# A change to a kernel

A Trainium2 kernel in raw Bass. Each change is traced through the code before it is run; then its result is given, and at the end why.

## The inputs

From the reference program:

~~~python
kernel_name = 'mk_seq_postln_d1_jaxref_r8_0a2040'
~~~

The reference program's inputs, by name, type and shape:

~~~text
L0_attn_x: float32 [8, 512, 128]
L0_attn_wq: float32 [128, 128]
L0_attn_w_down: float32 [128, 64]
L0_attn_wk_up: float32 [64, 128]
L0_attn_wv_up: float32 [64, 128]
L0_attn_wo: float32 [128, 128]
L0_ffn_norm_weight: float32 [128]
L0_ffn_router_w: float32 [8, 128]
L0_ffn_sw1: float32 [128, 512]
L0_ffn_sb1: float32 [512]
L0_ffn_sw2: float32 [512, 128]
L0_ffn_sb2: float32 [128]
L0_ffn_ew1: float32 [8, 128, 512]
L0_ffn_eb1: float32 [8, 512]
L0_ffn_ew2: float32 [8, 512, 128]
L0_ffn_eb2: float32 [8, 128]
~~~

## The kernel

This version passes the check below. Parts that the changes do not touch are left out, as marked.

~~~python
from contextlib import ExitStack
import numpy as np
import concourse.bass as bass
from concourse import mybir
F32 = mybir.dt.float32
BF16 = mybir.dt.bfloat16
F32R = mybir.dt.float32r
U32 = mybir.dt.uint32
ACT = mybir.ActivationFunctionType
ALU = mybir.AluOpType
AXIS_X = mybir.AxisListType.X
P = 128
N_HEAD = 16
PAGE = 32
ROPE_THETA = 10000.0
TOPK = 2
LN_EPS = 1e-5
RMS_EPS = 1e-8
TOPK_EPS = 1e-6
HALF = 64
PARTS = 3
TERMS = [(0, 1), (1, 0), (0, 0), (2, 0), (0, 2), (1, 1)]
COPIES = [[slice(0, 5, 2), slice(1, 6, 4), slice(3, 4)], [slice(1, 4), slice(0, 6, 5), slice(4, 5)]]
MASK_BIG = -1.0e38
class Engine:
    def __init__(self, engine):
        self.engine, self.past = engine, {}
    def wait_ge(self, sem, value):
        if value > self.past.get(sem.name, 0):
            self.past[sem.name] = value
            self.engine.wait_ge(sem, value)
def due(starts, step, offset=0):
    of = lambda b: offset if isinstance(offset, int) else offset[max(0, b + 3 - len(starts))]
    return [b for b, first in starts.items() if first + of(b) == step]
def build(nc, x, xT_in, wq2, w_downT, wkv_up, wo, norm_weight, router_wT, sw1, sw2, sb2, b1T_in,
          ew1, ew2, eb2, rope_cos, rope_sin, stack_rows, identb_in, ident_in,
          before_in, prior_in, region_in, thresholds_in, upto_in, tile_index_in, token_in, out):
    B, T, E = x.shape
    L = w_downT.shape[0]
    D = E // N_HEAD
    NE, _, H = ew1.shape
    assert E == P and D == 8 and T == 512
    QT = T // P
    NT = B * QT
    HT = H // P
    NP = N_HEAD // 2
    GH = 4
    NG = N_HEAD // GH
    PPB = P // PAGE
    N_MASK = QT * (PPB - 1)
    ROWS_CONST = PARTS + N_MASK
    ROW_TERM = PARTS
    ROW_MASK = ROW_TERM + D * len(TERMS)
    DEPTH = ROW_MASK + N_MASK
    assert DEPTH <= HALF
    SCALE = 1.0 / float(np.sqrt(D))
    VW = 32
    PAIR = 2 * D
    SLOTS = 10
    LAG = 34
    NSTACK = 3
    FT = 2 * P
    ROWS = NT * P + FT
    N_TILES = NT * P * TOPK // FT + NE - 1
    MAX_E_TILES = NT * P // FT
    NPROB = 12
    N_SHARED = NT // 2
    FINAL = [(b, b + 2) for b in range(0, B - 2, 2)] + [(B - 2, B - 1), (B - 1, B)]
    ROW_W = E + 4
    GROUPS = B * NG
    PER_B = NG * SLOTS
    PER_H = PER_B // 2
    STEPS = GROUPS * SLOTS + LAG + 10
    PROJECT = [{b: PER_B * b - (63 if b else 51) for b in range(B)}, {b: PER_B * b - (63 if b else 90) for b in range(B)}]
    FOLD = PROJECT[1][0] + 6
    FIRST = FOLD
    LOADS = [{b: PER_B * b - (23 if b else 32) for b in range(B)}, {b: PER_B * b - (23 if b else 51) for b in range(B)}]
    TOKENS = {b: PER_B * b + 64 for b in range(B)}
    WEIGHTS = {f: PER_B * 7 + (4 if f < 3 else 24 if f in (3, NE) else 44) for f in range(NE + 1)}
    MAXIMA = {(b, half): PER_B * b + PER_H * (half + 1) for b in range(B) for half in range(2)}
    VALUES = {b: PER_B * b + 12 for b in range(B)}
    FINISH = {b: PER_B * (b + 2) for b in range(B)}
    SPLIT = {f: STEPS + 7 * f + (2 if f else -6) for f in range(NE + 1)}
    SHARED = {m: STEPS + 7 * m for m in range(N_SHARED)}
    PLAIN, COS, SWAPPED, SIN = (0, 12), (2, 14), (2, 15), (4, 17)
    ROPE, HIGH, REST1, MID, LOW, STORE = (5, 19), (8, 23), (10, 25), (11, 26), (12, 27), (18, 38)
    HEADS, SHARES_OF = ((4, 4, 0), (6, 6, 1)), (8, 8, 2)
    ATTN_T, ATTN_T_OUT, WO, ADD = (14, 14, 5), (16, 16, 6), (24, 24, 12), (26, 26, 13)
    STATS, AGGR, NORM, XN = ((27, 27, 14), (28, 28, 14)), (30, 30, 15), (46, 46, 16), (55, 55, 17)
    XN_T, XN_T_OUT, XN_LO = (66, 60, 40), (68, 61, 41), (84, 66, 43)
    ROUTER, GATE, TOKEN = (76, 66, 47), (77, 67, 48), (73, 62, 45)
    SIGMOID, ABOVE, EQUAL = ((83, 68, 49), (84, 68, 49)), (85, 69, 50), (86, 69, 50)
    TIES, SUM, ORDER, CHOOSE = (87, 70, 51), (89, 70, 51), (90, 71, 52), (91, 71, 52)
    PICK, SHARES, RANK = ((92, 72, 53), (93, 72, 53)), ((94, 73, 54), (95, 73, 54)), (96, 74, 55)
    AHEAD, ROWS_OF, ROW, META = (98, 75, 56), ((102, 76, 57), (103, 76, 57)), (104, 77, 58), (105, 77, 58)
    SCATTER = [(106 + 2 * n, 80 + 4 * n, 59 + 2 * n) for n in range(TOPK * QT)]
    PLAN = FINISH[B - 1] + META[2] + 1
    LAST = SHARED[N_SHARED - 1] + 10
# ... lines 99 to 139 left out
    with ctx:
        def sb(name, shape, dt=F32, side="left"):
            return ctx.enter_context(nc.sbuf_tensor(name, shape, dt, side=side))
        def sem(name):
            return ctx.enter_context(nc.semaphore(name))
        psum = ctx.enter_context(nc.psum_tensor("psum", [P, 8, 512], F32))
        EXP_BANKS, MAX_BANKS, PV_BANK, MISC_BANKS = (0, 1, 2), (3, 4), 5, (6, 7)
        x_tok = sb("x_tok", [P, NT, E])
        ident = sb("ident", [P, P])
# ... lines 149 to 166 left out
        minus_half = sb("minus_half", [P, 2 * QT])
        before = sb("before", [P, NE, NE], BF16)
        W = H + HT * E
        Q_WORDS = K_WORDS = NP * T // 2
        S_WORDS = Q_WORDS + K_WORDS
        recycled = sb("recycled", [P, max(2 * S_WORDS, (NE + 1) * W)])
        w_sb = recycled[:, 0:(NE + 1) * W].rearrange("p (f w) -> p f w", w=W)
        FIRST_FFNS = S_WORDS // W
# ... lines 175 to 197 left out
        def asb(name, shape, dt=F32):
            return att.enter_context(nc.sbuf_tensor(name, shape, dt))
# ... lines 200 to 206 left out
        V_BLOCK = GH * VW + PAIR
# ... lines 208 to 242 left out
        f_stats = sb("f_stats", [P, 2, QT, 6])
        f_moments = sb("f_moments", [P, NT, 2])
        f_rstd = sb("f_rstd", [P, NT])
        f_shift = sb("f_shift", [P, NT])
        y_pair = recycled[:, 0:B * TOPK * QT * E].rearrange("p (b k q e) -> p b k q e", b=B, k=TOPK, q=QT)
        scr_qk = nc.dram_tensor("scr_qk", [B, 2, 2, len(TERMS), HALF, T], BF16, kind="Internal").ap()
        xs_dram = nc.dram_tensor("xs_dram", [NE * ROWS + FT, ROW_W], F32, kind="Internal").ap()
        ys_dram = nc.dram_tensor("ys_dram", [TOPK * NT * P + 3 * FT, E], F32, kind="Internal").ap()
        scr_m = nc.dram_tensor("scr_m", [B, 2, PARTS * N_HEAD // 2, T], BF16, kind="Internal").ap()
# ... lines 252 to 270 left out
        s_route, s_rows = sem("route"), sem("rows")
        s_scatter = [sem(f"scatter{i}") for i in range(3)]
        s_whi, s_wlo = sem("w_hi"), sem("w_lo")
        s_plan, s_table = sem("plan"), sem("table")
        s_regend, s_pad, s_padtile, s_token = sem("region_end"), sem("pad"), sem("pad_tile"), sem("token")
        s_spill = sem("spill")
        s_xs = [sem(f"xs_in{i}") for i in range(3)]
        s_ys = [sem(f"ys_out{i}") for i in range(3)]
        s_turn, s_xhi, s_xlo, s_w1, s_w2 = (sem(n) for n in ("x_turned", "x_hi", "x_lo", "w1", "w2"))
        s_hid, s_g, s_o, s_y = sem("hid"), sem("g"), sem("o"), sem("y")
        s_meta, s_ready = sem("y_meta"), sem("y_ready")
        s_bias, s_ysum, s_comb = sem("bias"), sem("y_sum"), sem("combined")
        s_yin = [sem(f"y_in{b}") for b in range(B)]
        s_fvar, s_frstd, s_final, s_out = sem("f_var"), sem("f_rstd"), sem("final"), sem("out")
        pe, act, dve, pool, sp = (Engine(e) for e in (nc.tensor, nc.scalar, nc.vector, nc.gpsimd, nc.sync))
        N_LATE = 16 * 14
        N_ROWS = 16 * 6
        N_STORE = 16 * 2 * PARTS
        def pool_did(*key):
            return s_pool, pooled[key] + 1
        def first_did(job, s):
            return s_first, 4 * (1 - s) + ("rope", "rest1", "mid", "low").index(job) + 1
        def spare_bank(key):
            return psum[:, MISC_BANKS[spare[key] % 2], :]
        def full(key):
            return s_full[spare[key] % 2], spare[key] // 2 + 1
        def freed(key):
            return s_free[spare[key] % 2], spare[key] // 2 + 1
        def bank_before(key):
            return s_free[spare[key] % 2], spare[key] // 2
        def load_of(b, half):
            return 16 * (6, 4)[half] * (b // NSTACK + 1)
        def maxima_of(b, half):
            return 32 * (2 * (b // NSTACK) + half + 1)
        def probs_at(G, s):
            return (G * SLOTS + s) % NPROB
        PV_PIECES = [(0, 0, 2 * P), (0, 2 * P, T), (1, P, 5 * P // 2), (1, 5 * P // 2, T), (3, 3 * P, T), (2, 2 * P, T)]
        def pv_of_slot(G, s):
            return 6 * G + (2 if s < GH else 5 if s < 2 * GH else 6)
        def exp_plan(g, s):
            if s < GH:
                return [(g * GH + (s ^ 1), 0, 0)]
            if s < 2 * GH:
                return [(g * GH + (s - GH ^ 1), 1, 0), (g * GH + (s - GH ^ 1), 3, 3 * P)]
            return [(g * GH + (2 * GH + 1 - s) + 2 * i, 2, 2 * P * i) for i in range(2)]
        def max_plan(g, s):
            if s < GH:
                return [(g * GH + s, 3, 0)]
            if s < 2 * GH:
                return [(g * GH + s - GH, 2, 0), (g * GH + s - GH, 0, 3 * P)]
            return [(g * GH + (s - 2 * GH) + 2 * i, 1, 2 * P * i) for i in range(2)]
        def scores_at(step):
            return (*divmod(step - LAG, SLOTS), *divmod(step, SLOTS))
        pair_of = lambda m: slice(2 * m, 2 * m + 2)
        rows_of = lambda dram, first: dram[bass.ds(first, FT), :].rearrange("(j p) e -> p j e", p=P)
        def after_attention(engine):
            engine.wait_ge(*full(("rank", B - 1)))
            engine.wait_ge(*freed(("router", B - 1)))
            engine.wait_ge(s_rows, B)
            engine.wait_ge(*pool_did("xn_lo", B - 1))
            engine.wait_ge(s_outT, GROUPS // 2)
        def sync_program():
            dma = nc.sync.dma_start
            def load_xT(b):
                dma(xT[b % NSTACK][:, :], xT_in[b]).then_inc(s_xT[b % NSTACK], 16)
            def place_rows(i):
                bf = lambda s, first, n: (stack_rows[s, first:first + n, :].bitcast(BF16).unsqueeze(1)
                                          .broadcast_to([n, NP, T]))
                for hp in range(2):
                    r = HALF * hp
                    dma(k_stack[i][r:r + PARTS, :, :], bf(1, 0, PARTS)).then_inc(s_rows_in[i], 16)
                    dma(k_stack[i][r + ROW_MASK:r + DEPTH, :, :], bf(1, PARTS, N_MASK)).then_inc(s_rows_in[i], 16)
                    dma(q_stack[i][r + ROW_MASK:r + DEPTH, :, :], bf(0, PARTS, N_MASK)).then_inc(s_rows_in[i], 16)
            def load_first_rows(b):
                i = b % NSTACK
                if b >= NSTACK:
                    sp.wait_ge(s_exp_full, PER_B * (b - NSTACK + 1))
                for hp in range(2):
                    dma(q_stack[i][HALF * hp:HALF * hp + PARTS, :, :],
                        stack_rows[0, 0:PARTS, :].bitcast(BF16).unsqueeze(1).broadcast_to([PARTS, NP, T])
                        ).then_inc(s_stack[0][i], 16)
            def load_stack(b, s, half):
                i = b % NSTACK
                heads = slice(half * NP // 2, (half + 1) * NP // 2)
                sp.wait_ge(s_store[s], N_STORE * (b + 1))
                for hp in range(2):
                    r = HALF * hp + ROW_TERM
                    dma((q_stack, k_stack)[s][i][r:r + D * len(TERMS), heads, :],
                        scr_qk[b, s, hp].rearrange("n (d j) t -> (n d) j t", d=D)[:, heads, :]
                        ).then_inc(s_stack[half][i], 16)
            def load_weights(f):
                w1, w2 = (sw1, sw2) if f == 0 else (ew1[f - 1], ew2[f - 1])
                dma(w_sb[:, f, 0:H], w1).then_inc(s_weights, 16)
                dma(w_sb[:, f, H:W].rearrange("p (t o) -> p t o", o=E),
                    w2.rearrange("(t p) o -> p t o", p=P)).then_inc(s_weights, 16)
# ... lines 366 to 374 left out
            for step in range(FIRST, LAST):
                for b, half in due(MAXIMA, step, 3):
                    sp.wait_ge(*freed(("maxima", b, half)))
                    dma(scr_m[b, half], mT[half][:, :]).then_inc(s_mst[half], 16)
                    sp.wait_ge(s_mst[half], 16 * (b + 1))
                    sp.wait_ge(s_max, PER_B * b + PER_H * (half + 1))
                    for hp in range(2):
                        dma(q_stack[b % NSTACK][HALF * hp:HALF * hp + PARTS, 4 * half:4 * half + 4, :],
                            scr_m[b, half].rearrange("(c j h) t -> h c j t", c=PARTS, h=2)[hp]
                            ).then_inc(s_mld[b % NSTACK], 16)
                for s in range(2):
                    for b in due(PROJECT[s], step, STORE[s]):
                        for c, job in enumerate(("high", "mid", "low")):
                            if c == 0:
                                sp.wait_ge(s_high[s], b + 1)
                            else:
                                sp.wait_ge(*pool_did(job, b, s) if b else first_did(job, s))
                            for hp in range(2):
                                rows = slice(HALF * hp, HALF * (hp + 1))
# ... lines 394 to 403 left out
                for b in due(VALUES, step, 2):
                    if b + NSTACK < B:
                        sp.wait_ge(*full(("values", b)))
                        load_xT(b + NSTACK)
                if step == LOADS[0][0] + 1:
                    place_rows(1)
                    load_xT(2)
                if step == PER_H + 5:
                    dma(ident[:, :], ident_in).then_inc(s_late, 16)
                    for dst, src in ((wo_sb[:, :], wo), (nw_col[:, :], norm_weight.rearrange("(p a) -> p a", a=1)),
                                     (rwT_raw[:, :], router_wT), (b1T[:, :], b1T_in),
# ... lines 415 to 427 left out
                for f, first in WEIGHTS.items():
                    if step == first:
                        sp.wait_ge(s_exp_full, PER_B * (B - 1 if FIRST_FFNS <= f < 2 * FIRST_FFNS else B - 2))
                        load_weights(f)
            sp.wait_ge(s_padtile, 1)
            dma(rows_of(xs_dram, NE * ROWS), pad[:, :, :]).then_inc(s_pad, 16)
            sp.wait_ge(s_regend, 1)
            for e_ in range(NE):
                first = nc.sync.value_load(region_end[0:1, e_:e_ + 1], min_val=0, max_val=NE * ROWS - FT)
                dma(rows_of(xs_dram, first), pad[:, :, :]).then_inc(s_pad, 16)
            after_attention(sp)
            for u in range(N_TILES):
                sp.wait_ge(s_table, 1)
                row = nc.sync.value_load(table[0:1, 1, u:u + 1], min_val=0, max_val=NE * ROWS)
                sp.wait_ge(s_pad, 16 * (NE + 1))
                for i in range(3):
                    sp.wait_ge(s_scatter[i], 16 * TOPK * QT * len(range(i, B, 3)))
                sp.wait_ge(s_turn, u - 2)
                sp.wait_ge(s_meta, 5 * (u - 2))
                dma(x_in[u % 3][:, :, :], rows_of(xs_dram, row)).then_inc(s_xs[u % 3], 16)
            for r in range(3):
                sp.wait_ge(s_ys[r], 16 * 2 * len(range(r, N_TILES, 3)))
            sp.wait_ge(s_o, N_SHARED + N_TILES)
            sp.wait_ge(s_w2, N_TILES)
            sp.wait_ge(s_wlo, NE + 1)
            for b in range(B):
                for k in range(TOPK):
                    first = k * NT * P + b * T
                    dma(y_pair[:, b, k, :, :],
                        ys_dram[first:first + T, :].rearrange("(q p) e -> p q e", p=P)).then_inc(s_yin[b], 16)
            out_v = out.rearrange("b (q p) e -> b p q e", p=P)
            for b in range(B):
                sp.wait_ge(s_final, QT * (b + 1))
                dma(out_v[b], x_tok[:, b * QT:(b + 1) * QT, :]).then_inc(s_out, 16)
            sp.wait_ge(s_out, 16 * B)
        def tensor_program():
            mm, turn = nc.tensor.matmul, nc.tensor.transpose
            def exp_scores(G, s, i):
                b, g = divmod(G, NG)
                n = G * SLOTS + s
                plan = exp_plan(g, s)
                if i < len(plan):
                    h, kt, at = plan[i]
                    j, hp = divmod(h, 2)
                    rows = slice(HALF * hp, HALF * hp + DEPTH)
# ... lines 473 to 514 left out
            def hidden(n, w, xh, xl):
                for i in range(2):
                    bank = psum[:, (2 * n + i) % 4, :]
                    pe.wait_ge(s_g, 2 * (n - 2) + i + 1)
                    for c in range(2):
                        at = slice((2 * i + c) * P, (2 * i + c + 1) * P)
                        dst = bank[:, c * FT:(c + 1) * FT]
                        mm(dst, w[:, 0, at], xh, start=True, stop=False)
                        mm(dst, w[:, 0, at], xl, start=False, stop=False)
                        ins = mm(dst, w[:, 1, at], xh, start=False, stop=True)
                    ins.then_inc(s_hid, 1)
            def project_out(n, w2):
                bank = psum[:, 4 + n % 2, :]
                pe.wait_ge(s_g, 2 * n + 2)
                pe.wait_ge(s_y, n - 1)
                for j in range(2):
                    for t4 in range(HT):
                        ins = mm(bank[:, j * P:(j + 1) * P], g_f[n % 2][:, t4, j * P:(j + 1) * P], w2[:, t4, :],
                                 start=(t4 == 0), stop=(t4 == HT - 1))
                ins.then_inc(s_o, 1)
# ... lines 535 to 646 left out
            for i in range(-1, N_TILES + 1):
                if i + 1 < N_TILES:
                    u = i + 1
                    bank = psum[:, 6 + u % 2, :]
                    pe.wait_ge(s_xs[u % 3], 16 * (u // 3 + 1))
                    pe.wait_ge(s_xlo, u - 1)
                    turn(bank[:, 0:P], x_in[u % 3][:, 0, 0:E], ident[:, :])
                    turn(bank[:, P:2 * P], x_in[u % 3][:, 1, 0:E], ident[:, :]).then_inc(s_turn, 1)
                if 0 <= i < N_TILES:
                    pe.wait_ge(s_xlo, i + 1)
                    pe.wait_ge(s_w1, i + 1)
                    hidden(N_SHARED + i, w1_cur[i % 2], x_hi[i % 2][:, :], x_lo[i % 2][:, :])
                if 0 <= i - 1:
                    pe.wait_ge(s_w2, i)
                    project_out(N_SHARED + i - 1, w2_cur[(i - 1) % 2])
        def scalar_program():
            activate = nc.scalar.activation
            def relu(n, bias):
                for t4 in range(HT):
                    k, c = divmod(t4, 2)
                    act.wait_ge(s_hid, 2 * n + k + 1)
                    act.wait_ge(s_o, n - 1)
                    ins = activate(g_f[n % 2][:, t4, :], psum[:, (2 * n + k) % 4, c * FT:(c + 1) * FT],
                                   ACT.Relu, bias=bias(t4))
                    if c == 1:
                        ins.then_inc(s_g, 1)
            for step in range(FIRST, LAST):
                X, sx, M, s = scores_at(step)
# ... lines 675 to 681 left out
                if sx == 4 and 1 <= X <= GROUPS and X % 2 == 0:
                    b, a = divmod(X // 2 - 1, 2)
                    act.wait_ge(s_pv, 6 * X)
                    if b >= 1:
                        act.wait_ge(*full(("heads", b - 1, 1)))
                    activate(outT[:, a, :], psum[:, PV_BANK, :], ACT.Copy).then_inc(s_outT, 1)
                for b, half in due(MAXIMA, step, 3):
                    act.wait_ge(*full(("maxima", b, half)))
# ... lines 690 to 704 left out
                for s_ in range(2):
                    for b in due(PROJECT[s_], step, SIN[s_]):
                        if b == 0:
                            continue
                        act.wait_ge(*full(("swapped", b, s_)))
                        act.wait_ge(*pool_did("rest1", b - 1, s_) if b != 1 else first_did("rest1", s_))
                        activate(turned[s_][:, :], spare_bank(("swapped", b, s_)), ACT.Copy
                                 ).then_inc(freed(("swapped", b, s_))[0], 1)
                    for b in due(PROJECT[s_], step, HIGH[s_]):
                        act.wait_ge(*pool_did("rope", b, s_) if b else first_did("rope", s_))
                        act.wait_ge(s_store[s_], N_STORE * b)
                        activate(parts[s_][:, 0, :], turned[s_][:, :], ACT.Copy).then_inc(s_high[s_], 1)
                for b in due(FINISH, step, ATTN_T_OUT):
                    act.wait_ge(*full(("attnT", b)))
                    if b >= 1:
                        act.wait_ge(*full(("wo", b - 1)))
                    activate(attnT[:, :], spare_bank(("attnT", b)), ACT.Copy).then_inc(freed(("attnT", b))[0], 1)
                for b in due(FINISH, step, XN_T_OUT):
                    act.wait_ge(*full(("xnT", b)))
# ... lines 724 to 728 left out
                for b in due(FINISH, step, TOKEN):
                    act.wait_ge(s_late, N_LATE)
                    act.wait_ge(s_scatter[b % 3], 16 * TOPK * QT * (b // 3))
                    activate(xn[b % 3][:, :, E + 1], token[:, b * QT:(b + 1) * QT], ACT.Copy).then_inc(s_token, 1)
                for b in due(FINISH, step, GATE):
                    act.wait_ge(*full(("router", b)))
# ... lines 735 to 739 left out
                for f in due(SPLIT, step):
# ... lines 741 to 745 left out
                    for s_ in range(2):
                        act.wait_ge(s_store[s_], N_STORE * B)
                    activate(w1_split[:, f, 0, :], w_sb[:, f, 0:H], ACT.Copy, scale=nw_col[:, 0:1]).then_inc(s_whi, 1)
                for m in due(SHARED, step, 1):
                    relu(m, lambda t4: b1T[:, t4:t4 + 1])
            after_attention(act)
            act.wait_ge(s_table, 1)
            for i in range(-1, N_TILES):
                if i + 1 < N_TILES:
                    u = i + 1
                    act.wait_ge(s_turn, u + 1)
                    act.wait_ge(s_hid, 2 * (N_SHARED + u - 1))
                    activate(x_hi[u % 2][:, :], psum[:, 6 + u % 2, 0:FT], ACT.Copy).then_inc(s_xhi, 1)
                if 0 <= i:
                    expert = nc.scalar.value_load(table[0:1, 0, i:i + 1], min_val=0, max_val=NE - 1)
                    relu(N_SHARED + i, lambda t4: b1T[:, bass.ds((expert + 1) * HT + t4, 1)])
            for b in range(B):
                act.wait_ge(s_frstd, 2 * [first <= b < last for first, last in FINAL].index(True) + 2)
                for t in range(b * QT, (b + 1) * QT):
                    activate(x_tok[:, t, :], x_tok[:, t, :], ACT.Identity, bias=f_shift[:, t:t + 1],
                             scale=f_rstd[:, t:t + 1]).then_inc(s_final, 1)
        def vector_program():
            v = nc.vector
            def plan_tiles():
                dve.wait_ge(*pool_did("xn_lo", B - 1))
                dve.wait_ge(s_outT, GROUPS // 2)
                dve.wait_ge(*freed(("rank", B - 1)))
                v.tensor_copy(region_end[:, :], filled[:, :]).then_inc(s_regend, 1)
                v.tensor_tensor(cum[:, :], filled[:, :], region[:, :], ALU.subtract).then_inc(s_plan, 1)
                dve.wait_ge(s_plan, 1)
                v.tensor_tensor(over[:, :, :], cum[:, :].unsqueeze(2).broadcast_to([P, NE, MAX_E_TILES]),
                                thresholds[:, :, :], ALU.is_gt).then_inc(s_plan, 1)
                dve.wait_ge(s_plan, 2)
                v.tensor_reduce(n_tiles[:, :], over[:, :, :], AXIS_X, ALU.add).then_inc(s_plan, 1)
                dve.wait_ge(s_plan, 3)
                v.tensor_tensor(cum_all[:, :, :], n_tiles[:, :].unsqueeze(1).broadcast_to([P, NE, NE]),
                                upto[:, :, :], ALU.mult).then_inc(s_plan, 1)
                dve.wait_ge(s_plan, 4)
                v.tensor_reduce(cum[:, :], cum_all[:, :, :], AXIS_X, ALU.add).then_inc(s_plan, 1)
                per_tile = lambda a: a[:, :].unsqueeze(1).broadcast_to([P, N_TILES, NE])
                dve.wait_ge(s_plan, 5)
                v.tensor_tensor(passed[:, :, :], tile_index[:, :, :], per_tile(cum), ALU.is_ge).then_inc(s_plan, 1)
                dve.wait_ge(s_plan, 6)
                v.tensor_tensor(passed_n[:, :, :], passed[:, :, :], per_tile(n_tiles), ALU.mult).then_inc(s_plan, 1)
                dve.wait_ge(s_plan, 7)
                v.tensor_reduce(t_before[:, :], passed_n[:, :, :], AXIS_X, ALU.add).then_inc(s_plan, 1)
                v.tensor_reduce(t_expert[:, :], passed[:, :, :], AXIS_X, ALU.add).then_inc(s_plan, 1)
                dve.wait_ge(s_plan, 9)
                v.tensor_tensor(t_before[:, :], tile_index[:, :, 0], t_before[:, :], ALU.subtract).then_inc(s_plan, 1)
                v.tensor_scalar(t_row[:, :], t_expert[:, :], float(ROWS), None, ALU.mult).then_inc(s_plan, 1)
                dve.wait_ge(s_plan, 11)
                v.scalar_tensor_tensor(out=t_row[:, :], in0=t_before[:, :], scalar=float(FT), in1=t_row[:, :],
                                       op0=ALU.mult, op1=ALU.add).then_inc(s_plan, 1)
                v.tensor_scalar(table[:, 0, :], t_expert[:, :], float(NE - 1), None, ALU.min).then_inc(s_plan, 1)
                dve.wait_ge(s_plan, 12)
                v.tensor_scalar(table[:, 1, :], t_row[:, :], float(NE * ROWS), None, ALU.min).then_inc(s_table, 1)
            for step in range(FIRST, LAST):
                if step == FINISH[0] - 4:
# ... lines 804 to 832 left out
                for b, half in due(MAXIMA, step):
# ... lines 834 to 840 left out
                    if b or half:
                        dve.wait_ge(*full(("maxima", b, 0) if half else ("maxima", b - 1, 1)))
                    v.tensor_copy(part(0), m).then_inc(s_mneg, 1)
                    dve.wait_ge(s_mneg, at + 2)
                    v.tensor_tensor(m_rest[:, :, :], m, part(0), ALU.subtract).then_inc(s_mneg, 1)
                    dve.wait_ge(s_mneg, at + 3)
                    v.tensor_copy(part(1), m_rest[:, :, :]).then_inc(s_mneg, 1)
# ... lines 848 to 977 left out
                for b in due(FINISH, step, ROW):
                    dve.wait_ge(s_route, 19 * b + 18)
                    v.tensor_reduce(row_f[:, :, :], picked[:, TOPK:, :, :], AXIS_X, ALU.add).then_inc(s_route, 1)
                for b in due(FINISH, step, META):
                    dve.wait_ge(s_route, 19 * b + 19)
# ... lines 983 to 992 left out
                for m in due(SHARED, step, 9):
                    dve.wait_ge(s_o, m + 1)
                    dve.wait_ge(*pool_did("xn", m // 2))
                    v.tensor_tensor(x_tok[:, pair_of(m), :],
                                    psum[:, 4 + m % 2, 0:FT].rearrange("p (j e) -> p j e", j=2),
                                    x_tok[:, pair_of(m), :], ALU.add).then_inc(s_y, 1)
                if step == PLAN:
                    plan_tiles()
# ... lines 1001 to 1003 left out
            for i in range(-1, N_TILES + 2):
                if i + 1 < N_TILES:
                    u = i + 1
                    expert[u] = v.value_load(table[0:1, 0, u:u + 1], min_val=0, max_val=NE - 1)
                    dve.wait_ge(s_hid, 2 * (N_SHARED + u - 1))
                    v.tensor_copy(w1_cur[u % 2][:, :, :],
                                  w1_split[:, bass.ds(expert[u] + 1, 1), :, :].squeeze(1)).then_inc(s_w1, 1)
                if 0 <= i - 2:
# ... lines 1012 to 1014 left out
                    v.tensor_tensor(y_out[u % 3][:, :, :],
                                    psum[:, 4 + n % 2, 0:FT].rearrange("p (j e) -> p j e", j=2),
                                    b2_rows[:, bass.ds(expert[u] + 1, 1), :].broadcast_to([P, 2, E]), ALU.add
                                    ).then_inc(s_y, 1)
                if i + 1 < N_TILES:
                    u = i + 1
                    dve.wait_ge(s_xhi, u + 1)
                    dve.wait_ge(s_hid, 2 * (N_SHARED + u - 1))
                    v.tensor_tensor(x_lo[u % 2][:, :], psum[:, 6 + u % 2, 0:FT], x_hi[u % 2][:, :].bitcast(F32),
                                    ALU.subtract).then_inc(s_xlo, 1)
                if 0 <= i - 2:
                    u, n = i - 2, N_SHARED + i - 2
                    dve.wait_ge(s_y, n + 1)
                    v.tensor_tensor(y_out[u % 3][:, :, :], y_out[u % 3][:, :, :],
                                    y_share[u % 3][:, :].unsqueeze(2).broadcast_to([P, 2, E]), ALU.mult
                                    ).then_inc(s_ready, 1)
                if 0 <= i < N_TILES:
                    u = i
                    dve.wait_ge(s_o, N_SHARED + u - 1)
                    v.tensor_copy(w2_cur[u % 2][:, :, :],
                                  w_sb[:, bass.ds(expert[u] + 1, 1), H:W].squeeze(1)
# ... lines 1036 to 1044 left out
                    dve.wait_ge(s_ys[u % 3], 16 * 2 * (u // 3))
                    v.scalar_tensor_tensor(out=y_row_f[:, :], in0=second[:, :], scalar=float(NT * P),
                                           in1=x_meta(1), op0=ALU.mult, op1=ALU.add).then_inc(s_meta, 1)
                    v.tensor_tensor(y_share[u % 3][:, :], second[:, :], x_meta(3), ALU.mult).then_inc(s_meta, 1)
                    dve.wait_ge(s_meta, 5 * u + 2)
                    dve.wait_ge(s_spill, 1)
                    v.tensor_tensor(y_row[u % 3][:, :], y_row_f[:, :], spill[:, u % 3, :], ALU.min
                                    ).then_inc(s_meta, 1)
                    dve.wait_ge(s_meta, 5 * u + 3)
                    v.tensor_tensor(y_share[u % 3][:, :], y_share[u % 3][:, :], x_meta(2), ALU.add
                                    ).then_inc(s_meta, 1)
            tiles_of = lambda b: slice(b * QT, (b + 1) * QT)
            for i in range(B + 1):
                if i < B:
                    dve.wait_ge(s_bias, i + 1)
                    dve.wait_ge(s_ysum, i + 1)
                    v.tensor_tensor(x_tok[:, tiles_of(i), :], x_tok[:, tiles_of(i), :], y_pair[:, i, 0, :, :],
                                    ALU.add).then_inc(s_comb, 1)
                if 0 <= i - 1:
                    b = i - 1
                    dve.wait_ge(s_comb, 9 * b + 1)
                    for j in range(QT):
                        v.bn_stats(f_stats[:, b % 2, j, :], x_tok[:, b * QT + j, :]).then_inc(s_comb, 1)
                    dve.wait_ge(s_comb, 9 * b + 5 + (i < B))
                    for j in range(QT):
                        v.bn_aggr(f_moments[:, b * QT + j, :], f_stats[:, b % 2, j, :]).then_inc(s_comb, 1)
                    dve.wait_ge(s_comb, 9 * b + 9 + (i < B))
                    v.tensor_scalar(f_rstd[:, tiles_of(b)], f_moments[:, tiles_of(b), 1], LN_EPS, None, ALU.add)
                    v.tensor_scalar(f_shift[:, tiles_of(b)], f_moments[:, tiles_of(b), 0], -1.0, None, ALU.mult
                                    ).then_inc(s_fvar, 1)
        def gpsimd_program():
            g = nc.gpsimd
            for i in range(2):
                pool.wait_ge(s_pool, 2 * i)
                g.memset(v_aug[i][:, :, :], 0.0).then_inc(s_pool, 1)
                pool.wait_ge(s_pool, 2 * i + 1)
                g.memset(v_of[i][:, :, :, :, D:D + 1], 1.0).then_inc(s_pool, 1)
            pool.wait_ge(s_pool, 4)
            g.memset(minus_half[:, :], -0.5).then_inc(s_pool, 1)
            for step in range(FIRST, LAST):
                for s_ in range(2):
                    for b in due(PROJECT[s_], step, ROPE[s_]):
# ... lines 1087 to 1090 left out
                        pool.wait_ge(s_rope_in, 32)
                        g.tensor_tensor(turned[s_][:, :], turned[s_][:, :], sin_sb[:, :], ALU.mult).then_inc(s_pool, 1)
                    for b in due(PROJECT[s_], step, ROPE[s_]):
                        if b == 0:
                            continue
                        pool.wait_ge(s_pool, pooled["rope", b, s_])
                        pool.wait_ge(*freed(("plain", b, s_)))
                        g.tensor_tensor(turned[s_][:, :], turned[s_][:, :], raw[s_][:, :], ALU.add).then_inc(s_pool, 1)
                    for b in due(PROJECT[s_], step, REST1[s_]):
                        if b == 0:
# ... lines 1101 to 1116 left out
                for b in due(FINISH, step, NORM):
# ... lines 1118 to 1121 left out
                    pool.wait_ge(s_mom, 2 * QT * (b + 1))
                    g.tensor_scalar(rstd[:, :], var, LN_EPS, None, ALU.add).then_inc(s_pool, 1)
                    pool.wait_ge(s_pool, pooled["norm", b, 1])
                    g.tensor_tensor(rstd[:, :], rstd[:, :], minus_half[:, 0:QT], ALU.pow).then_inc(s_pool, 1)
                    for j in range(QT):
                        pool.wait_ge(s_pool, pooled["norm", b, 2 + j])
                        g.tensor_scalar(x_tok[:, b * QT + j, :], x_tok[:, b * QT + j, :], moments[:, j, 0:1],
                                        rstd[:, j:j + 1], ALU.subtract, ALU.mult).then_inc(s_pool, 1)
                    pool.wait_ge(s_pool, pooled["norm", b, 2 + QT])
                    g.tensor_tensor(rms[:, :], rstd[:, :], rstd[:, :], ALU.mult).then_inc(s_pool, 1)
                    pool.wait_ge(s_pool, pooled["norm", b, 3 + QT])
                    g.tensor_tensor(rms[:, :], rms[:, :], var, ALU.mult).then_inc(s_pool, 1)
                    pool.wait_ge(s_pool, pooled["norm", b, 4 + QT])
                    g.tensor_scalar(rms[:, :], rms[:, :], RMS_EPS, None, ALU.add).then_inc(s_pool, 1)
                    pool.wait_ge(s_pool, pooled["norm", b, 5 + QT])
                    g.tensor_tensor(rms[:, :], rms[:, :], minus_half[:, 0:QT], ALU.pow).then_inc(s_pool, 1)
                for b in due(FINISH, step, XN):
                    pool.wait_ge(s_pool, pooled["xn", b])
                    pool.wait_ge(s_scatter[b % 3], 16 * TOPK * QT * (b // 3))
                    g.tensor_tensor(xn[b % 3][:, :, 0:E], x_tok[:, b * QT:(b + 1) * QT, :],
                                    rms[:, :].unsqueeze(2).broadcast_to([P, QT, E]), ALU.mult).then_inc(s_pool, 1)
                for b in due(FINISH, step, XN_LO):
                    flat = lambda a: a[:, b * QT:(b + 1) * QT, :].rearrange("p q t -> p (q t)")
# ... lines 1145 to 1148 left out
                for n in range(TOPK * QT):
                    for b in due(FINISH, step, SCATTER[n]):
# ... lines 1151 to 1153 left out
                        if B - 3 <= b < B - 1:
                            ended = sum(1 for first in SHARED.values() if first + 9 < step)
                            if ended:
                                pool.wait_ge(s_y, ended)
                        g.indirect_dma_start(
                            xs_dram, bass.IndirectOffsetOnAxis(row_of[:, k, b * QT + j:b * QT + j + 1], 0),
                            xn[b % 3][:, j, :], None).then_inc(s_scatter[b % 3], 16)
            for u in range(N_TILES):
                pool.wait_ge(s_ready, u + 1)
                pool.wait_ge(s_meta, 5 * u + 5)
                for j in range(2):
                    g.indirect_dma_start(ys_dram, bass.IndirectOffsetOnAxis(y_row[u % 3][:, j:j + 1], 0),
                                         y_out[u % 3][:, j, :], None).then_inc(s_ys[u % 3], 16)
                if u < B:
                    pool.wait_ge(s_pool, len(pooled))
                    pool.wait_ge(s_bias, u)
                    pool.wait_ge(s_y, N_SHARED)
                    g.tensor_tensor(x_tok[:, u * QT:(u + 1) * QT, :], x_tok[:, u * QT:(u + 1) * QT, :],
                                    b2_rows[:, 0:1, :].broadcast_to([P, QT, E]), ALU.add).then_inc(s_bias, 1)
            def sum_rows(b):
                pool.wait_ge(s_yin[b], 16 * TOPK)
                g.tensor_tensor(y_pair[:, b, 0, :, :], y_pair[:, b, 0, :, :], y_pair[:, b, 1, :, :], ALU.add
                                ).then_inc(s_ysum, 1)
            summed = 0
            for n, (first, last) in enumerate(FINAL):
                for b in range(summed, min(last + 3, B)):
                    sum_rows(b)
                summed = min(last + 3, B)
                of = slice(first * QT, last * QT)
                pool.wait_ge(s_fvar, last)
                pool.wait_ge(s_frstd, 2 * n)
                g.tensor_tensor(f_rstd[:, of], f_rstd[:, of], minus_half[:, 0:(last - first) * QT], ALU.pow
                                ).then_inc(s_frstd, 1)
                pool.wait_ge(s_frstd, 2 * n + 1)
                g.tensor_tensor(f_shift[:, of], f_shift[:, of], f_rstd[:, of], ALU.mult).then_inc(s_frstd, 1)
        sync_program()
        tensor_program()
        scalar_program()
        vector_program()
        gpsimd_program()
_INS = ["L0_attn_x", "L0_attn_xT", "L0_attn_wq2", "L0_attn_w_downT", "L0_attn_wkv_up", "L0_attn_wo",
        "L0_ffn_norm_weight", "L0_ffn_router_wT", "L0_ffn_sw1", "L0_ffn_sw2", "L0_ffn_sb2", "L0_ffn_b1T",
        "L0_ffn_ew1", "L0_ffn_ew2", "L0_ffn_eb2"]
def columns(E):
    pair, half, d = np.meshgrid(np.arange(N_HEAD // 2), np.arange(2), np.arange(E // N_HEAD), indexing="ij")
    return (pair * 2 * (E // N_HEAD) + half * (E // N_HEAD) + d).transpose(1, 2, 0).ravel()
def laid_out(inputs):
    x, wq, wk, wo = (inputs[f"L0_attn_{n}"] for n in ("x", "wq", "wk_up", "wo"))
    E = x.shape[2]
# ... lines 1203 to 1214 left out
def shape_constants(T, E, n_expert, n_token):
    D = E // N_HEAD
# ... lines 1217 to 1244 left out
def kernel(**inputs):
# ... lines 1246 to 1251 left out
    def give(name, a):
        a = _np.ascontiguousarray(a)
        arrays[name] = a
        args.append(nc.dram_tensor(name, a.shape, _mybir.dt.from_np(a.dtype), kind="ExternalInput").ap())
# ... lines 1256 to 1258 left out
    B, T, E = inputs["L0_attn_x"].shape
    for i, a in enumerate(shape_constants(T, E, inputs["L0_ffn_ew1"].shape[0], B * T)):
        give(f"const_{i}", a)
    args.append(nc.dram_tensor("out", (B, T, E), F32, kind="ExternalOutput").ap())
# ... lines 1263 to 1266 left out
~~~

## The check

Each version is built for the chip and then run in the instruction-level simulator with its race detector on. The run must end, and the outputs must be finite and agree with the reference within bounds. A version can fail by a data race, a semaphore race, a deadlock, NaN or inf, wrong values, a read of memory that it has not written, or a refusal by the build. The simulator fills memory that was never written with NaN and refuses most reads of bytes that still belong to an earlier tile.

## Change 1, to the kernel above

~~~diff
--- before.py
+++ after.py
@@ -65,7 +65,6 @@
     MAX_E_TILES = NT * P // FT
     NPROB = 12
     N_SHARED = NT // 2
-    FINAL = [(b, b + 2) for b in range(0, B - 2, 2)] + [(B - 2, B - 1), (B - 1, B)]
     ROW_W = E + 4
     GROUPS = B * NG
     PER_B = NG * SLOTS
@@ -280,8 +279,8 @@
         s_hid, s_g, s_o, s_y = sem("hid"), sem("g"), sem("o"), sem("y")
         s_meta, s_ready = sem("y_meta"), sem("y_ready")
         s_bias, s_ysum, s_comb = sem("bias"), sem("y_sum"), sem("combined")
-        s_yin = [sem(f"y_in{b}") for b in range(B)]
-        s_fvar, s_frstd, s_final, s_out = sem("f_var"), sem("f_rstd"), sem("final"), sem("out")
+        s_yin = [[sem(f"y_in{b}_{k}") for k in range(TOPK)] for b in range(B)]
+        s_fvar, s_frstd, s_final, s_final_v, s_out = (sem(n) for n in ("f_var", "f_rstd", "final", "final_v", "out"))
         pe, act, dve, pool, sp = (Engine(e) for e in (nc.tensor, nc.scalar, nc.vector, nc.gpsimd, nc.sync))
         N_LATE = 16 * 14
         N_ROWS = 16 * 6
@@ -323,6 +322,12 @@
             return (*divmod(step - LAG, SLOTS), *divmod(step, SLOTS))
         pair_of = lambda m: slice(2 * m, 2 * m + 2)
         rows_of = lambda dram, first: dram[bass.ds(first, FT), :].rearrange("(j p) e -> p j e", p=P)
+        ACT_TILES = QT // 2
+        def ended_tiles(b):
+            return QT * (b + 1) if b < B - 1 else QT * (B - 1) + ACT_TILES
+        def final_tiles(b, first, last):
+            bank = (6, 7, 0, 1, 2, 3, 4, 5)[0 if b == B - 1 and first >= ACT_TILES else b]
+            return psum[:, bank, first * E:last * E]
         def after_attention(engine):
             engine.wait_ge(*full(("rank", B - 1)))
             engine.wait_ge(*freed(("router", B - 1)))
@@ -454,10 +459,12 @@
                 for k in range(TOPK):
                     first = k * NT * P + b * T
                     dma(y_pair[:, b, k, :, :],
-                        ys_dram[first:first + T, :].rearrange("(q p) e -> p q e", p=P)).then_inc(s_yin[b], 16)
+                        ys_dram[first:first + T, :].rearrange("(q p) e -> p q e", p=P)).then_inc(s_yin[b][k], 16)
             out_v = out.rearrange("b (q p) e -> b p q e", p=P)
             for b in range(B):
-                sp.wait_ge(s_final, QT * (b + 1))
+                sp.wait_ge(s_final, ended_tiles(b))
+                if b == B - 1:
+                    sp.wait_ge(s_final_v, QT - ACT_TILES)
                 dma(out_v[b], x_tok[:, b * QT:(b + 1) * QT, :]).then_inc(s_out, 16)
             sp.wait_ge(s_out, 16 * B)
         def tensor_program():
@@ -659,6 +666,34 @@
                 if 0 <= i - 1:
                     pe.wait_ge(s_w2, i)
                     project_out(N_SHARED + i - 1, w2_cur[(i - 1) % 2])
+            def add_tokens(b, first, last):
+                mm(final_tiles(b, first, last), ident[:, :],
+                   x_tok[:, b * QT + first:b * QT + last, :].rearrange("p q e -> p (q e)"), start=True, stop=False,
+                   skip_group_check=True)
+            def add_rows(b, k, first, last):
+                return mm(final_tiles(b, first, last), ident[:, :],
+                          y_pair[:, b, k, first:last, :].rearrange("p q e -> p (q e)"), start=False,
+                          stop=(k == TOPK - 1), skip_group_check=True)
+            pe.wait_ge(s_xlo, N_TILES)
+            pe.wait_ge(s_bias, B)
+            for b in range(B):
+                if b >= 2:
+                    pe.wait_ge(s_g, 2 * (N_SHARED + N_TILES))
+                if b >= 6:
+                    pe.wait_ge(s_y, N_SHARED + N_TILES)
+                add_tokens(b, 0, QT if b < B - 1 else ACT_TILES)
+            for b in range(B):
+                if b == B - 1:
+                    pe.wait_ge(s_final, QT)
+                    add_tokens(b, ACT_TILES, QT)
+                for k in range(TOPK):
+                    pe.wait_ge(s_yin[b][k], 16)
+                    if b < B - 1:
+                        ins = add_rows(b, k, 0, QT)
+                    else:
+                        add_rows(b, k, 0, ACT_TILES)
+                        ins = add_rows(b, k, ACT_TILES, QT)
+                ins.then_inc(s_ysum, 1)
         def scalar_program():
             activate = nc.scalar.activation
             def relu(n, bias):
@@ -760,10 +795,11 @@
                     expert = nc.scalar.value_load(table[0:1, 0, i:i + 1], min_val=0, max_val=NE - 1)
                     relu(N_SHARED + i, lambda t4: b1T[:, bass.ds((expert + 1) * HT + t4, 1)])
             for b in range(B):
-                act.wait_ge(s_frstd, 2 * [first <= b < last for first, last in FINAL].index(True) + 2)
-                for t in range(b * QT, (b + 1) * QT):
-                    activate(x_tok[:, t, :], x_tok[:, t, :], ACT.Identity, bias=f_shift[:, t:t + 1],
-                             scale=f_rstd[:, t:t + 1]).then_inc(s_final, 1)
+                act.wait_ge(s_frstd, 2 * b + 2)
+                for j in range(QT if b < B - 1 else ACT_TILES):
+                    t = b * QT + j
+                    activate(x_tok[:, t, :], final_tiles(b, j, j + 1), ACT.Identity,
+                             bias=f_shift[:, t:t + 1], scale=f_rstd[:, t:t + 1]).then_inc(s_final, 1)
         def vector_program():
             v = nc.vector
             def plan_tiles():
@@ -1054,24 +1090,24 @@
                     v.tensor_tensor(y_share[u % 3][:, :], y_share[u % 3][:, :], x_meta(2), ALU.add
                                     ).then_inc(s_meta, 1)
             tiles_of = lambda b: slice(b * QT, (b + 1) * QT)
-            for i in range(B + 1):
-                if i < B:
-                    dve.wait_ge(s_bias, i + 1)
-                    dve.wait_ge(s_ysum, i + 1)
-                    v.tensor_tensor(x_tok[:, tiles_of(i), :], x_tok[:, tiles_of(i), :], y_pair[:, i, 0, :, :],
-                                    ALU.add).then_inc(s_comb, 1)
-                if 0 <= i - 1:
-                    b = i - 1
-                    dve.wait_ge(s_comb, 9 * b + 1)
-                    for j in range(QT):
-                        v.bn_stats(f_stats[:, b % 2, j, :], x_tok[:, b * QT + j, :]).then_inc(s_comb, 1)
-                    dve.wait_ge(s_comb, 9 * b + 5 + (i < B))
-                    for j in range(QT):
-                        v.bn_aggr(f_moments[:, b * QT + j, :], f_stats[:, b % 2, j, :]).then_inc(s_comb, 1)
-                    dve.wait_ge(s_comb, 9 * b + 9 + (i < B))
-                    v.tensor_scalar(f_rstd[:, tiles_of(b)], f_moments[:, tiles_of(b), 1], LN_EPS, None, ALU.add)
-                    v.tensor_scalar(f_shift[:, tiles_of(b)], f_moments[:, tiles_of(b), 0], -1.0, None, ALU.mult
-                                    ).then_inc(s_fvar, 1)
+            for b in range(B):
+                dve.wait_ge(s_ysum, b + 1)
+                if b >= 2:
+                    dve.wait_ge(s_comb, 8 * (b - 1))
+                for j in range(QT):
+                    v.bn_stats(f_stats[:, b % 2, j, :], final_tiles(b, j, j + 1)).then_inc(s_comb, 1)
+                dve.wait_ge(s_comb, 8 * b + 4)
+                for j in range(QT):
+                    v.bn_aggr(f_moments[:, b * QT + j, :], f_stats[:, b % 2, j, :]).then_inc(s_comb, 1)
+                dve.wait_ge(s_comb, 8 * b + 8)
+                v.tensor_scalar(f_rstd[:, tiles_of(b)], f_moments[:, tiles_of(b), 1], LN_EPS, None, ALU.add)
+                v.tensor_scalar(f_shift[:, tiles_of(b)], f_moments[:, tiles_of(b), 0], -1.0, None, ALU.mult
+                                ).then_inc(s_fvar, 1)
+            for j in range(ACT_TILES, QT):
+                t = (B - 1) * QT + j
+                dve.wait_ge(s_frstd, 2 * B - 1)
+                v.tensor_scalar(x_tok[:, t, :], final_tiles(B - 1, j, j + 1), f_moments[:, t, 0:1],
+                                f_rstd[:, t:t + 1], ALU.subtract, ALU.mult).then_inc(s_final_v, 1)
         def gpsimd_program():
             g = nc.gpsimd
             for i in range(2):
@@ -1170,21 +1206,11 @@
                     pool.wait_ge(s_y, N_SHARED)
                     g.tensor_tensor(x_tok[:, u * QT:(u + 1) * QT, :], x_tok[:, u * QT:(u + 1) * QT, :],
                                     b2_rows[:, 0:1, :].broadcast_to([P, QT, E]), ALU.add).then_inc(s_bias, 1)
-            def sum_rows(b):
-                pool.wait_ge(s_yin[b], 16 * TOPK)
-                g.tensor_tensor(y_pair[:, b, 0, :, :], y_pair[:, b, 0, :, :], y_pair[:, b, 1, :, :], ALU.add
-                                ).then_inc(s_ysum, 1)
-            summed = 0
-            for n, (first, last) in enumerate(FINAL):
-                for b in range(summed, min(last + 3, B)):
-                    sum_rows(b)
-                summed = min(last + 3, B)
-                of = slice(first * QT, last * QT)
-                pool.wait_ge(s_fvar, last)
-                pool.wait_ge(s_frstd, 2 * n)
-                g.tensor_tensor(f_rstd[:, of], f_rstd[:, of], minus_half[:, 0:(last - first) * QT], ALU.pow
-                                ).then_inc(s_frstd, 1)
-                pool.wait_ge(s_frstd, 2 * n + 1)
+            for b in range(B):
+                of = slice(b * QT, (b + 1) * QT)
+                pool.wait_ge(s_fvar, b + 1)
+                g.tensor_tensor(f_rstd[:, of], f_rstd[:, of], minus_half[:, 0:QT], ALU.pow).then_inc(s_frstd, 1)
+                pool.wait_ge(s_frstd, 2 * b + 1)
                 g.tensor_tensor(f_shift[:, of], f_shift[:, of], f_rstd[:, of], ALU.mult).then_inc(s_frstd, 1)
         sync_program()
         tensor_program()
~~~

### Trace

1. Hunks in order.
- `FINAL` is deleted.
- `s_yin` becomes a B×TOPK grid, and `s_final_v` is new.
- New helpers: `ACT_TILES`, `ended_tiles`, and `final_tiles`, which maps batches to PSUM banks (6,7,0,1,2,3,4,5).
- SP increments `s_yin[b][k]`, and its output waits change.
- PE gains `add_tokens`/`add_rows`: identity matmuls from `x_tok` and `y_pair` into PSUM, incrementing `s_ysum`.
- ACT normalizes from PSUM into `x_tok`, with two tiles only for the last batch.
- DVE drops its combine add, takes `bn_stats` from PSUM, and normalizes the last two tiles.
- GpSimd loses `sum_rows` and works per batch on `f_rstd` and `f_shift`.

2. Shapes. T=512 gives QT=4, so `ACT_TILES` is 2. `load_weights` at `PER_B * 7` together with a wait on `PER_B * (B - 1 ...)` fits B=8, for which the bank tuple has an entry per batch. `final_tiles(b, 0, QT)` is 4·128=512 fp32 = 2048 bytes, exactly one bank. For b=7, tiles 0–1 take bank 5 columns 0–255 and tiles 2–3 take bank 6 columns 256–511. `minus_half[:, 0:QT]` fits its 2·QT width.

3. Operand legality. `ident`, `x_tok` and `recycled` (so `y_pair`) come from `sb` with the F32 default. Stationary is [128,128], moving [128,512]; the Trainium skill's TensorE page gives 128×512 as the moving limit for all dtypes. The slices flatten contiguously. Identity as lhsT gives a plain copy, so the sum is tokens + row 0 + row 1, the value the removed adds formed. `bn_stats`, the DVE `tensor_scalar` and `activation` each take one PSUM tensor and write SBUF. GpSimd never gets a PSUM operand.

4. Are banks 6 and 7 free when PE writes batches 0 and 1? They held turned tiles, read by ACT (`x_hi`), then by DVE (`x_lo`). DVE waits `s_xhi, u + 1` before each `s_xlo` increment, so `pe.wait_ge(s_xlo, N_TILES)` covers both readers. PE already waited for `i + 1` = N_TILES in its last hidden trip, so the wrapper may drop the repeat harmlessly.

5. Banks 0–3 for b=2..5: `hidden` wrote them and `relu` reads them. The final `s_g` value is 2(N_SHARED+N_TILES), two per call, the last after every relu read in ACT order. Closed by `pe.wait_ge(s_g, 2 * (N_SHARED + N_TILES))`. Banks 4–5 for b=6,7 are read by DVE adds that increment `s_y` once per n; the wait is for all N_SHARED+N_TILES. Neither wait needs anything PE issues later.

6. Is `x_tok` complete when PE reads it? GpSimd adds the bias for u=0..7 after `s_y` N_SHARED, which follows the shared-output adds, and after all of `s_pool`. PE waits `s_bias` 8, so the removed DVE wait on `s_bias` reappears on PE. N_TILES exceeds 8 (32 plus NE−1), so all eight increments occur.

7. Accumulation flags. Per batch (for b=7, per half): one start=True, then k=0 and k=1 with start=False, stop on k=1. Could a later start wipe a partial sum? The skill's PSUM page says `first_mm` clears the whole bank in the written quadrants. Batches 0–6 each own a bank, and b=7's first half owns bank 5. The only reuse is bank 6, by `add_tokens(7, 2, 4)`, after batch 0's group has ended. Nothing open shares a cleared bank.

8. Bank 6 reuse against readers. Batch 0 is read by DVE `bn_stats`, then by ACT's four activations. PE waits `s_final` ≥ QT=4. ACT got there through `s_frstd` 2, which came through `s_fvar` 1, after DVE's statistics. Both readers are ordered. Cycle? Batch 0 needs only `s_ysum` 1, issued by PE at b=0 before the b=7 wait. No loop forms.

9. y rows. SP issues one DMA per (b,k), each raising its own semaphore by 16; PE waits 16 on `[b][k]`. Splitting the semaphore is what makes waiting for k=0 alone unambiguous. SP's `s_ys`, `s_o`, `s_w2` and `s_wlo` waits before overwriting `recycled` are untouched, and PE's final phase blocks none of their producers.

10. `s_ysum`: now incremented only by PE, once per batch, 8 in all. At b=7 the increment is on the last matmul, into bank 6, yet DVE also reads bank 5. The TensorE page states matmuls complete in program order, so bank 5's earlier writes are done too.

11. DVE counters. b=0: statistics take `s_comb` to 4, waited as 8·0+4; aggregates to 8, waited as 8. b=1: 12 and 16. b=2 overwrites `f_stats` slot 0, whose readers ended by 8, already waited. b=7: 60 and 64. Every wait counts all increments issued so far, with one issuer. The `f_rstd` write carries no increment, but `s_fvar` sits on the following `f_shift` write of the same strict FIFO queue.

12. GpSimd. b=0: `s_fvar` 1, pow makes `s_frstd` 1, wait 1, multiply makes 2. b=7: 15, then 16. The wait on `s_frstd, 2 * n` went away; is it needed? Pow b uses its own columns, disjoint from multiply b−1, and reads the constant `minus_half`. Its following wait 2b+1 counts every increment issued, so nothing can substitute. ACT's wait of 2b+2 depends on the increments arriving in queue order; the skill describes the GpSimd queue as strict FIFO, per Q7 core, and an instruction completes only when all cores are done. Core k therefore finishes multiply b before pow b+1, so the completion order holds.

13. Final writes. ACT overwrites `x_tok` tiles that PE read as moving data; PE's reads precede the batch's `s_ysum` increment, which precedes `s_frstd`. For b=7 ACT reads bank 5 for tiles 28–29 while DVE reads bank 6 for 30–31: distinct banks, so the collision rule is respected. DVE waits `s_frstd` 2B−1=15, the pow of b=7; it uses the mean and `f_rstd`, not the still-pending `f_shift`. GpSimd only reads `f_rstd` alongside. (x−mean)·rstd equals ACT's x·rstd+shift.

14. Output waits. b=0: 4; b=6: 28; b=7: 28+2=30, and ACT issues 7·4+2=30. `s_final_v` waits 2, and DVE makes 2. The last DMA covers both writers.

15. Semaphore growth is eight from `s_yin` and one from `s_final_v`; the full list is partly left out, so no total is formed. Partly omitted sections hold no printed use of `FINAL`.

16. Forecast: every new bank reuse and removed combine has an ordering chain. The riskiest access is the second use of bank 6 by `add_tokens(b, ACT_TILES, QT)`, closed by `pe.wait_ge(s_final, QT)`. Remaining doubt lies in builder acceptance of the fp32 identity matmuls and in the semaphore total. A pass is expected.

Verdict before the run: it passes the check (chance of passing: 85 in 100).

### Result

The version passed the check. It also gave the right result on a Trainium2 chip.

## Why change 1 passed

A near version failed with a data race:

~~~text
PsumBankConflict: PSUM bank conflict (core 0): Activation READ(psum) and the earlier DVE READ(psum) both use PSUM bank 5, partitions 0-31, and nothing orders them: the earlier instruction is DVE instruction #1237 and engine Activation is only synchronized with DVE instructions through #1235.
[cut]
~~~

From that version to this one (the hunks that bear on the fault; one other is left out):

~~~diff
--- before.py
+++ after.py
@@ -326,6 +326,7 @@
         def ended_tiles(b):
             return QT * (b + 1) if b < B - 1 else QT * (B - 1) + ACT_TILES
-        def final_bank(b):
-            return psum[:, (6, 7, 0, 1, 2, 3, 4, 5)[b], :]
+        def final_tiles(b, first, last):
+            bank = (6, 7, 0, 1, 2, 3, 4, 5)[0 if b == B - 1 and first >= ACT_TILES else b]
+            return psum[:, bank, first * E:last * E]
         def after_attention(engine):
             engine.wait_ge(*full(("rank", B - 1)))
@@ -666,19 +667,31 @@
                     pe.wait_ge(s_w2, i)
                     project_out(N_SHARED + i - 1, w2_cur[(i - 1) % 2])
-            flat = lambda a: a.rearrange("p q e -> p (q e)")
+            def add_tokens(b, first, last):
+                mm(final_tiles(b, first, last), ident[:, :],
+                   x_tok[:, b * QT + first:b * QT + last, :].rearrange("p q e -> p (q e)"), start=True, stop=False,
+                   skip_group_check=True)
+            def add_rows(b, k, first, last):
+                return mm(final_tiles(b, first, last), ident[:, :],
+                          y_pair[:, b, k, first:last, :].rearrange("p q e -> p (q e)"), start=False,
+                          stop=(k == TOPK - 1), skip_group_check=True)
+            pe.wait_ge(s_xlo, N_TILES)
+            pe.wait_ge(s_bias, B)
             for b in range(B):
-                pe.wait_ge(s_xlo, N_TILES)
-                pe.wait_ge(s_bias, B)
                 if b >= 2:
                     pe.wait_ge(s_g, 2 * (N_SHARED + N_TILES))
                 if b >= 6:
                     pe.wait_ge(s_y, N_SHARED + N_TILES)
-                mm(final_bank(b), ident[:, :], flat(x_tok[:, b * QT:(b + 1) * QT, :]), start=True, stop=False,
-                   skip_group_check=True)
+                add_tokens(b, 0, QT if b < B - 1 else ACT_TILES)
             for b in range(B):
+                if b == B - 1:
+                    pe.wait_ge(s_final, QT)
+                    add_tokens(b, ACT_TILES, QT)
                 for k in range(TOPK):
                     pe.wait_ge(s_yin[b][k], 16)
-                    ins = mm(final_bank(b), ident[:, :], flat(y_pair[:, b, k, :, :]), start=False,
-                             stop=(k == TOPK - 1), skip_group_check=True)
+                    if b < B - 1:
+                        ins = add_rows(b, k, 0, QT)
+                    else:
+                        add_rows(b, k, 0, ACT_TILES)
+                        ins = add_rows(b, k, ACT_TILES, QT)
                 ins.then_inc(s_ysum, 1)
         def scalar_program():
@@ -786,5 +799,5 @@
                 for j in range(QT if b < B - 1 else ACT_TILES):
                     t = b * QT + j
-                    activate(x_tok[:, t, :], final_bank(b)[:, j * E:(j + 1) * E], ACT.Identity,
+                    activate(x_tok[:, t, :], final_tiles(b, j, j + 1), ACT.Identity,
                              bias=f_shift[:, t:t + 1], scale=f_rstd[:, t:t + 1]).then_inc(s_final, 1)
         def vector_program():
@@ -1094,5 +1107,5 @@
                 t = (B - 1) * QT + j
                 dve.wait_ge(s_frstd, 2 * B - 1)
-                v.tensor_scalar(x_tok[:, t, :], final_bank(B - 1)[:, j * E:(j + 1) * E], f_moments[:, t, 0:1],
+                v.tensor_scalar(x_tok[:, t, :], final_tiles(B - 1, j, j + 1), f_moments[:, t, 0:1],
                                 f_rstd[:, t:t + 1], ALU.subtract, ALU.mult).then_inc(s_final_v, 1)
         def gpsimd_program():
~~~

The change could most easily have broken at the last batch, whose final tiles are normalized by two engines: ACT does tiles 0–1 by `activate(..., final_tiles(b, j, j + 1), ...)`, DVE does tiles 2–3 by `v.tensor_scalar(... final_tiles(B - 1, j, j + 1) ...)`. Nothing orders those two loops: ACT waits `s_frstd` 16, DVE waits 15, so both may read PSUM at once.

The line that keeps it right is `bank = (6, 7, 0, 1, 2, 3, 4, 5)[0 if b == B - 1 and first >= ACT_TILES else b]`: ACT reads bank 5, DVE reads bank 6. In the near version both used `final_bank(B - 1)`, index 7, bank 5. Its message names exactly that: an ACT read and an earlier DVE read of bank 5, unordered. The message gives only the DVE instruction's number, but it must be one of the `tensor_scalar` reads: the `bn_stats` reads of bank 5 precede the `s_fvar` increment, which ACT follows through `s_frstd`.

The rule, in the message and on the Trainium skill's PSUM page: two engines may not access one bank and quadrant at once, reads against reads included.

Moving tiles 2–3 into bank 6 reuses batch 0's bank. `pe.wait_ge(s_final, QT)` orders that: four ACT reads are done, and ACT reached them through `s_frstd`, `s_fvar` and so DVE's `bn_stats`.

The trace in hindsight. Step 13 decided it: ACT in bank 5 and DVE in bank 6, "distinct banks, so the collision rule is respected". Step 8 closed the reuse that this split needs.

Recounted: `s_comb` 60 and 64 at b=7, `s_frstd` 15 and 16, `s_final` 30 all agree with the code. One sentence of step 11 is too broad: the wait `s_comb, 8 * (b - 1)` counts 8 fewer than the increments issued by then, which is harmless because the batch before already waited for 8·b. Step 2's B=8 was inferred, and the bank tuple's eight entries support it. Steps 6 and 15 lean on left-out facts (`pooled`, the semaphore list).

The pass settles the builder's acceptance of the fp32 identity matmuls and the semaphore total. The chip run also gave the right result.

To carry over. When a change splits the last PSUM tiles between ACT and DVE with no semaphore between the two loops, check that they read different banks, and that any bank reused for the split waits for all its earlier readers.
